# A change to a kernel

A Trainium2 kernel in raw Bass. Each change is traced through the code before it is run; then its result is given, and at the end why.

## The inputs

From the reference program:

~~~python
kernel_name = 'mk_conv_preact_d1_conv_nchw128_4cbdc0'
_drawn_inputs = setup_inputs
def setup_inputs(seed: int = 0):
    np.random.seed(seed)
    _w = jnp.asarray
    def _rec_inputs():
        import jax
        import jax.numpy as jnp
        _gk = jax.random.key(seed)
        x = -9.26e-05 + 0.9999 * jax.random.normal(jax.random.fold_in(_gk, 1), (32, 128, 96, 96), jnp.float32)
        return x
    x = _rec_inputs()
    def _L0_conv_setup():
        import jax, jax.numpy as jnp
        import numpy as np
        from jax import lax
        K = 3
        PAD = (K - 1) // 2
        def _conv1x1(x, w, b):
            return jnp.einsum('nchw,oc->nohw', x, w) + b[None, :, None, None]
        key = jax.random.key(seed)
        ks = jax.random.split(key, 8)
        N, C, H, W = (32, 128, 96, 96)
        m = 4
        Cm = C // m
        planes = 128
        x = jax.random.normal(ks[0], (N, C, H, W), jnp.float32)
        w1 = jax.random.normal(ks[1], (Cm, C), jnp.float32) * 0.05
        b1 = jax.random.normal(ks[2], (Cm,), jnp.float32) * 0.05
        wk = jax.random.normal(ks[3], (Cm,), jnp.float32) * 0.05
        bk = jax.random.normal(ks[4], (Cm,), jnp.float32) * 0.05
        b_adap = jax.random.normal(ks[5], (Cm,), jnp.float32) * 0.05
        w_fuse = jax.random.normal(ks[6], (planes, Cm), jnp.float32) * 0.05
        b_fuse = jax.random.normal(ks[7], (planes,), jnp.float32) * 0.05
        return {'x': x, 'w1': w1, 'b1': b1, 'wk': wk, 'bk': bk, 'b_adap': b_adap, 'w_fuse': w_fuse, 'b_fuse': b_fuse}
    _L0_conv_all = _L0_conv_setup()
    _L0_conv_in = {k: v for k, v in _L0_conv_all.items() if k in ('w1', 'b1', 'wk', 'bk', 'b_adap', 'w_fuse', 'b_fuse', )}
    del _L0_conv_all
    return {
        "x": x,
        "L0_conv_w1": _L0_conv_in["w1"],
        "L0_conv_b1": _L0_conv_in["b1"],
        "L0_conv_wk": _L0_conv_in["wk"],
        "L0_conv_bk": _L0_conv_in["bk"],
        "L0_conv_b_adap": _L0_conv_in["b_adap"],
        "L0_conv_w_fuse": _L0_conv_in["w_fuse"],
        "L0_conv_b_fuse": _L0_conv_in["b_fuse"],
    }
def setup_inputs(seed=0):
    import zlib
    import numpy as np
    out = dict(_drawn_inputs(seed))
    spreads = {}
    factors = {'L0_conv_b_adap': 3.937}
    for name, (base, spread) in spreads.items():
        noise = np.random.default_rng([zlib.crc32(name.encode()), seed]).standard_normal(out[name].shape)
        drawn = base * np.exp(spread * noise) if base else spread * noise
        out[name] = jnp.asarray(drawn.astype(out[name].dtype))
    for name, factor in factors.items():
        out[name] = (out[name] * factor).astype(out[name].dtype)
    return out
~~~

## The kernel

This version passes the check below.

~~~python
import numpy as np
import concourse.bass as bass
from concourse import mybir
from contextlib import ExitStack
N, C, HGT, WID = 32, 128, 96, 96
PIX = HGT * WID
CM = 32
P = 128
GROUP = C // 32
EPS = 1e-5
TAPS = 9
CHUNKS = P // CM
CROWS = HGT // CHUNKS
CPIX = CROWS * WID
FROWS, FW = CROWS + 2, WID + 2
THIRDS = 3
TPIX = PIX // THIRDS
BLK = HGT // 3
AUNITS = [(0, 5), (5, 4), (9, 4), (13, 4), (17, 4), (21, 5)]
NA = len(AUNITS)
BROWS = 4
NB = CROWS // BROWS
BPIX = BROWS * WID
BANK = 512
CU = 2 * BANK
NC = PIX // CU
NX = 4
SETS = P // 32
HEAD, REST = 0, 1
SLOTS = 4
LAST, TSLOT = 2, 3
POOL_ADDS = (4, 7)
def dve_adds(u):
    return u - sum(v < u for v in POOL_ADDS)
def conv_kernel(nc, x_d, w1_d, vec_d, wf_d, const_d, out_d):
    f32, f32r, bf16 = mybir.dt.float32, mybir.dt.float32r, mybir.dt.bfloat16
    ALU, ACT, AX = mybir.AluOpType, mybir.ActivationFunctionType, mybir.AxisListType
    ctx = ExitStack()
    with ctx:
        def sb(name, shape, dt=f32):
            return ctx.enter_context(nc.sbuf_tensor(name, shape, dt))
        def sem(name):
            return ctx.enter_context(nc.semaphore(name))
        x_sb = sb("x_sb", [P, NX, PIX])
        f_sb = sb("f_sb", [P, FROWS, FW])
        fields = [sb(f"fields{i}", [P, CPIX], f32r) for i in range(2)]
        heads = [sb(f"heads{i}", [P, BPIX], f32r) for i in range(2)]
        z_sb = sb("z_sb", [P, 2, BANK])
        squares = sb("squares", [P, TPIX // 2], bf16)
        pairs = sb("pairs", [P, TPIX // 2])
        tapw = [[sb(f"tapw{i}{h}", [P, CHUNKS * P], f32r) for h in range(2)] for i in range(2)]
        w1_sb = sb("w1_sb", [P, P])
        w1_fold = sb("w1_fold", [P, 2, P])
        wf_sb = sb("wf_sb", [P, CHUNKS, P])
        tapsel = sb("tapsel", [P, P])
        const_sb = sb("const_sb", [P, 2 * P + 6])
        group_avg = const_sb[:, 0:P]
        slotmask = const_sb[:, P:2 * P]
        restmask = const_sb[:, 2 * P:2 * P + 1]
        minus_half = const_sb[:, 2 * P + 1:2 * P + 2]
        badap_mask = const_sb[:, 2 * P + 2:2 * P + 3]
        one_half_more = const_sb[:, 2 * P + 3:2 * P + 4]
        per_pixel = const_sb[:, 2 * P + 4:2 * P + 5]
        vec_sb = sb("vec_sb", [P, 5])
        b1, wk, bk, badap, bfuse = (vec_sb[:, i:i + 1] for i in range(5))
        tapcols = sb("tapcols", [P, 3, 32])
        zbias = sb("zbias", [P, 1])
        badap0 = sb("badap0", [P, 1])
        stats = sb("stats", [P, 2, THIRDS, 3])
        pooled = sb("pooled", [P, 2, TAPS + 1])
        fbias = sb("fbias", [P, 2])
        gates = sb("gates", [P, 2, TAPS])
        warm = sb("warm", [P, 1])
        sm = sb("sm", [P, 24])
        var_eps = sb("var_eps", [P, 1])
        ab_ps = [ctx.enter_context(nc.psum_tensor(f"ab_ps{i}", [P, BANK], f32)) for i in range(3)]
        c_ps = [ctx.enter_context(nc.psum_tensor(f"c_ps{i}", [P, 2, BANK], f32)) for i in range(2)]
        small_ps = ctx.enter_context(nc.psum_tensor("small_ps", [P, BANK], f32))
        mean_ps, var_ps = small_ps[:, 0:1], small_ps[:, 1:2]
        gate_ps = small_ps[:, 2:2 + TAPS + 1]
        zb_ps = small_ps[:, 16:17]
        w_loaded = sem("w_loaded")
        warm_zeroed = sem("warm_zeroed")
        wf_zeroed = sem("wf_zeroed")
        wf_loaded = sem("wf_loaded")
        tapcols_zeroed = sem("tapcols_zeroed")
        ready_dve = sem("ready_dve")
        ready_pool = sem("ready_pool")
        zb_summed = sem("zb_summed")
        x_loaded = [[sem(f"x_loaded{b}{t}") for t in range(THIRDS)] for b in range(NX)]
        x_stored = [[sem(f"x_stored{b}{t}") for t in range(THIRDS)] for b in range(NX)]
        pairs_ready = sem("pairs_ready")
        squared = sem("squared")
        summed = sem("summed")
        maxed = sem("maxed")
        pool_step = sem("pool_step")
        mean_own = sem("mean_own")
        mean_summed = sem("mean_summed")
        mean_ready = sem("mean_ready")
        spread_own = sem("spread_own")
        var_summed = sem("var_summed")
        var_ready = sem("var_ready")
        fold_ready = sem("fold_ready")
        gates_summed = sem("gates_summed")
        fbias_ready = sem("fbias_ready")
        gates_ready = sem("gates_ready")
        tapsel_ready = sem("tapsel_ready")
        tapw_summed = sem("tapw_summed")
        tapw_head = sem("tapw_head")
        tapw_rest = sem("tapw_rest")
        ab_summed = sem("ab_summed")
        f_ready = sem("f_ready")
        edges_zeroed = sem("edges_zeroed")
        head_ready = sem("head_ready")
        fields_ready = sem("fields_ready")
        c_summed = sem("c_summed")
        c_added = sem("c_added")
        c_copied = sem("c_copied")
        c_pool_added = sem("c_pool_added")
        class Img:
            def __init__(self, it, k):
                self.it, self.k = it, k
                self.buf, self.par = k % NX, k % 2
            def __add__(self, d):
                return Img(self.it, self.k + d)
            def n(self, per, more):
                if isinstance(self.it, int):
                    return (NX * self.it + self.k) * per + more
                assert self.k * per + more > 0
                return self.it * (NX * per) + (self.k * per + more)
            def use(self, more):
                if isinstance(self.it, int):
                    return 16 * (self.it + self.k // NX + more)
                assert self.k // NX + more > 0
                return self.it * 16 + 16 * (self.k // NX + more)
            def dram(self, ap, t):
                if isinstance(self.it, int):
                    return ap[NX * self.it + self.k, :, t * TPIX:(t + 1) * TPIX]
                return ap[bass.ds(self.it * NX + self.k, 1), :, t * TPIX:(t + 1) * TPIX].rearrange(
                    "o c w -> (o c) w")
        def wait(eng, s, value):
            if not isinstance(value, int) or value > 0:
                eng.wait_ge(s, value)
        def xt(img, t):
            return x_sb[:, img.buf, t * TPIX:(t + 1) * TPIX]
        def run_slots(eng, slot, first=2):
            trips = (N - 4) // NX
            for s in range(-2, first):
                slot(Img(0, s), s)
            with eng.Fori(0, trips) as it:
                for j in range(first, first + NX):
                    slot(Img(it, j), None)
            for s in range(first + trips * NX, N + 1):
                slot(Img(0, s), s)
        def fold_at(s):
            return (3, 4, 5) if s == 0 else (2, 4, 5) if s == 1 else (0, 2, 3)
        def has(s, d):
            return s is None or 0 <= s + d < N
        block = ctx.enter_context(nc.Block())
        @block.sync
        def _(sp):
            def load(img, t):
                wait(sp, x_stored[img.buf][t], img.use(0))
                sp.dma_start(xt(img, t), img.dram(x_d, t)).then_inc(x_loaded[img.buf][t], 16)
            for n in range(2):
                for t in range(THIRDS):
                    load(Img(0, n), t)
                if n == 0:
                    sp.dma_start(const_sb[:], const_d).then_inc(w_loaded, 16)
                    sp.dma_start(vec_sb[:], vec_d).then_inc(w_loaded, 16)
                    sp.dma_start(w1_sb[:], w1_d).then_inc(w_loaded, 16)
                    sp.wait_ge(wf_zeroed, 1)
                    for q in range(CHUNKS):
                        sp.dma_start(wf_sb[q * CM:(q + 1) * CM, q, :], wf_d).then_inc(wf_loaded, 16)
            def slot(img, s):
                if has(s, 3) and (s is None or s > -2):
                    for t in range(THIRDS):
                        load(img + 3, t)
            run_slots(sp, slot, first=1)
            for img in range(N - NX, N):
                for t in range(THIRDS):
                    sp.wait_ge(x_stored[img % NX][t], 16 * (img // NX + 1))
        @block.gpsimd
        def _(pool):
            nc.gpsimd.memset(f_sb[:], 0.0).then_inc(ready_pool, 1)
            def pair(img, t):
                third = xt(img, t)
                wait(pool, x_loaded[img.buf][t], img.use(1))
                wait(pool, summed, img.n(THIRDS, t))
                nc.gpsimd.tensor_tensor(pairs[:], third[:, 0:TPIX // 2], third[:, TPIX // 2:TPIX],
                                        ALU.add).then_inc(pairs_ready, 1)
            STEPS = 15
            def then(ins, img, k):
                ins.then_inc(pool_step, 1)
                pool.wait_ge(pool_step, img.n(STEPS, k))
            def fold_means(img):
                st = stats[:, img.par]
                wait(pool, squared, img.n(6, 6))
                wait(pool, summed, img.n(THIRDS, THIRDS))
                then(nc.gpsimd.tensor_tensor(sm[:, 0:3], st[:, 0, :], st[:, 1, :], ALU.add), img, 1)
                then(nc.gpsimd.tensor_tensor(sm[:, 20:23], sm[:, 0:3], st[:, 2, :], ALU.add), img, 2)
                nc.gpsimd.tensor_tensor(sm[:, 4:5], sm[:, 20:21], per_pixel, ALU.mult).then_inc(mean_own, 1)
                then(nc.gpsimd.tensor_tensor(sm[:, 3:4], sm[:, 21:22], sm[:, 22:23], ALU.add), img, 3)
                pool.wait_ge(mean_own, img.n(1, 1))
                then(nc.gpsimd.tensor_tensor(sm[:, 5:6], sm[:, 3:4], per_pixel, ALU.mult), img, 4)
                then(nc.gpsimd.tensor_tensor(sm[:, 6:7], sm[:, 4:5], x_sb[:, img.buf, 0:1], ALU.subtract),
                     img, 5)
                then(nc.gpsimd.tensor_tensor(sm[:, 7:8], sm[:, 6:7], sm[:, 6:7], ALU.mult), img, 6)
                then(nc.gpsimd.tensor_tensor(sm[:, 8:9], sm[:, 5:6], sm[:, 7:8], ALU.subtract), img, 7)
            def fold_spread(img):
                pool.wait_ge(mean_ready, img.n(1, 1))
                then(nc.gpsimd.tensor_tensor(sm[:, 9:10], sm[:, 4:5], pooled[:, img.par, TAPS:TAPS + 1],
                                             ALU.subtract), img, 8)
                then(nc.gpsimd.tensor_tensor(sm[:, 10:11], sm[:, 9:10], sm[:, 9:10], ALU.mult), img, 9)
                nc.gpsimd.tensor_tensor(sm[:, 11:12], sm[:, 8:9], sm[:, 10:11], ALU.add
                                        ).then_inc(spread_own, 1)
            def fold_weights(img):
                pool.wait_ge(var_ready, img.n(1, 1))
                v, r0, rstd = var_eps[:], sm[:, 12:13], sm[:, 16:17]
                then(nc.gpsimd.tensor_tensor(r0, v, minus_half, ALU.pow), img, 10)
                then(nc.gpsimd.tensor_tensor(sm[:, 17:18], v, minus_half, ALU.mult), img, 11)
                then(nc.gpsimd.tensor_tensor(sm[:, 13:14], r0, r0, ALU.mult), img, 12)
                then(nc.gpsimd.tensor_tensor(sm[:, 14:15], sm[:, 13:14], sm[:, 17:18], ALU.mult), img, 13)
                then(nc.gpsimd.tensor_tensor(sm[:, 15:16], sm[:, 14:15], one_half_more, ALU.add), img, 14)
                then(nc.gpsimd.tensor_tensor(rstd, r0, sm[:, 15:16], ALU.mult), img, 15)
                wait(pool, ab_summed, (img + -2).n(NA + NB, NA))
                nc.gpsimd.tensor_tensor(w1_fold[:, img.par, :], w1_sb[:], rstd.to_broadcast([P, P]),
                                        ALU.mult).then_inc(fold_ready, 1)
            def place_gates(img):
                wait(pool, gates_ready, img.n(1, 1))
                wait(pool, tapw_summed, img.n(1, 0))
                g = gates[:, img.par, :]
                sel = tapsel[:, :].rearrange("p (c j r) -> p c j r", c=SETS, j=SLOTS)
                msk = slotmask.rearrange("p (c j r) -> p c j r", c=SETS, j=SLOTS)
                rows = 2 * CHUNKS
                nc.gpsimd.tensor_tensor(sel[:, :, 0:LAST, :], msk[:, :, 0:LAST, :],
                                        g[:, 0:TAPS - 1].rearrange("p (c j r) -> p c j r", c=SETS, r=1
                                                                   ).to_broadcast([P, SETS, LAST, rows]),
                                        ALU.mult).then_inc(tapsel_ready, 1)
                nc.gpsimd.tensor_tensor(sel[:, :, LAST, :], msk[:, :, LAST, :],
                                        g[:, TAPS - 1:TAPS].rearrange("p (c r) -> p c r", c=1
                                                                      ).to_broadcast([P, SETS, rows]),
                                        ALU.mult).then_inc(tapsel_ready, 1)
            def pool_add(img, k):
                u = POOL_ADDS[k]
                wait(pool, c_copied, img.n(len(POOL_ADDS), k + 1))
                part = x_sb[:, img.buf, u * CU:(u + 1) * CU].rearrange("p (b w) -> p b w", b=2)
                nc.gpsimd.tensor_tensor(part, z_sb[:], part, ALU.add).then_inc(c_pool_added, 1)
            def slot(img, s):
                done, fold, later = img + -1, img + 1, img + 2
                if s == -1:
                    pair(fold, 2)
                    pool.wait_ge(w_loaded, 48)
                    nc.gpsimd.tensor_tensor(badap0[:], badap, badap_mask, ALU.mult).then_inc(ready_pool, 1)
                    fold_means(fold)
                    fold_spread(fold)
                    fold_weights(fold)
                    nc.gpsimd.tensor_copy(tapsel[:], slotmask).then_inc(ready_pool, 1)
                    pool.wait_ge(ready_pool, 3)
                    pair(later, 0)
                    pair(later, 1)
                    return
                if has(s, 0):
                    place_gates(img)
                if s == 0:
                    pair(fold, 2)
                    fold_means(fold)
                    fold_spread(fold)
                    fold_weights(fold)
                    pair(later, 0)
                    return
                if s == 1:
                    pair(fold, 1)
                if has(s, 1):
                    pair(fold, 2)
                    fold_means(fold)
                if has(s, 2):
                    pair(later, 0)
                if has(s, 1):
                    fold_spread(fold)
                if has(s, -1):
                    pool_add(done, 0)
                if has(s, 1):
                    fold_weights(fold)
                if has(s, 2):
                    pair(later, 1)
                if has(s, -1):
                    pool_add(done, 1)
            run_slots(pool, slot)
        @block.scalar
        def _(act):
            act.wait_ge(warm_zeroed, 1)
            nc.scalar.activation(warm[:], warm[:], ACT.Square)
            def square(img, t, h):
                if h == 0:
                    wait(act, x_loaded[img.buf][t], img.use(1))
                wait(act, squared, img.n(2 * THIRDS, 2 * t + h))
                half = xt(img, t)[:, h * (TPIX // 2):(h + 1) * (TPIX // 2)]
                nc.scalar.activation(squares[:], half, ACT.Square, bias=x_sb[:, img.buf, 0:1], scale=-1.0,
                                     accum_out=stats[:, img.par, t, 1 + h:2 + h]).then_inc(squared, 1)
            def total(img, t):
                act.wait_ge(pairs_ready, img.n(THIRDS, t + 1))
                nc.scalar.activation(pairs[:], pairs[:], ACT.Copy,
                                     accum_out=stats[:, img.par, t, 0:1]).then_inc(summed, 1)
            def take_f(img, u):
                r, n = AUNITS[u]
                if u == 0:
                    act.wait_ge(fbias_ready, img.n(1, 1))
                act.wait_ge(ab_summed, img.n(NA + NB, u + 1))
                nc.scalar.activation(f_sb[:, r:r + n, 1:1 + WID],
                                     ab_ps[u % 3][:, 0:n * WID].rearrange("p (r w) -> p r w", w=WID),
                                     ACT.Relu, bias=fbias[:, img.par:img.par + 1]).then_inc(f_ready, 1)
            def head(img, u):
                act.wait_ge(ab_summed, img.n(NA + NB, NA + u + 1))
                wait(act, fields_ready, img.n(NB, u - 1))
                nc.scalar.activation(heads[u % 2][:], ab_ps[(NA + u) % 3][:, 0:BPIX],
                                     ACT.Copy).then_inc(head_ready, 1)
            def copy_c(img, k):
                u = POOL_ADDS[k]
                act.wait_ge(c_summed, img.n(NC, u + 1))
                wait(act, c_pool_added, img.n(len(POOL_ADDS), k))
                nc.scalar.activation(z_sb[:], c_ps[(img.k + u) % 2][:], ACT.Identity,
                                     bias=zbias[:]).then_inc(c_copied, 1)
            def store(img, t):
                u = NC // THIRDS * (t + 1)
                if u > dve_adds(u):
                    wait(act, c_pool_added, img.n(len(POOL_ADDS), u - dve_adds(u)))
                wait(act, c_added, img.n(dve_adds(NC), dve_adds(u)))
                act.dma_start(img.dram(out_d, t), xt(img, t)).then_inc(x_stored[img.buf][t], 16)
            def tap_head(img):
                act.wait_ge(tapw_summed, img.n(1, 1))
                nc.scalar.activation(tapw[img.par][HEAD][:], small_ps[:], ACT.Copy).then_inc(tapw_head, 1)
            def slot(img, s):
                done, later = img + -1, img + 2
                def takes(us):
                    if has(s, 0):
                        for u in us:
                            take_f(img, u)
                def heads_of(u):
                    if has(s, 0):
                        head(img, u)
                def squares_of(t, h):
                    if has(s, 1 if t == 2 else 2):
                        square(img + 1 if t == 2 else later, t, h)
                def totals(t):
                    if has(s, 1 if t == 2 else 2):
                        total(img + 1 if t == 2 else later, t)
                def copies(k):
                    if has(s, -1):
                        copy_c(done, k)
                def stores(t):
                    if has(s, -1):
                        store(done, t)
                if s == -1:
                    squares_of(2, 0)
                    squares_of(2, 1)
                    totals(2)
                    for t in (0, 1):
                        squares_of(t, 0)
                        squares_of(t, 1)
                    return
                if s == 0:
                    act.wait_ge(ready_dve, 3)
                    act.wait_ge(ready_pool, 1)
                    takes([0, 1])
                    total(img + 1, 0)
                    takes([2, 3])
                    squares_of(2, 0)
                    takes([4])
                    total(img + 1, 1)
                    takes([5])
                    tap_head(img)
                    squares_of(2, 1)
                    heads_of(0)
                    totals(2)
                    heads_of(1)
                    heads_of(2)
                    squares_of(0, 0)
                    heads_of(3)
                    squares_of(0, 1)
                    heads_of(4)
                    heads_of(5)
                    squares_of(1, 0)
                    squares_of(1, 1)
                    return
                if s == 1:
                    takes([0, 1, 2, 3])
                    total(img + 1, 0)
                    squares_of(2, 0)
                    takes([4, 5])
                    stores(0)
                    tap_head(img)
                    total(img + 1, 1)
                    heads_of(0)
                    copies(0)
                    squares_of(2, 1)
                    heads_of(1)
                    totals(2)
                    heads_of(2)
                    stores(1)
                    squares_of(0, 0)
                    squares_of(0, 1)
                    heads_of(3)
                    copies(1)
                    totals(0)
                    heads_of(4)
                    squares_of(1, 0)
                    squares_of(1, 1)
                    heads_of(5)
                    stores(2)
                    totals(1)
                    return
                takes([0])
                squares_of(2, 0)
                takes([1])
                squares_of(2, 1)
                takes([2, 3])
                totals(2)
                takes([4, 5])
                stores(0)
                if has(s, 0):
                    tap_head(img)
                heads_of(0)
                copies(0)
                squares_of(0, 0)
                heads_of(1)
                squares_of(0, 1)
                heads_of(2)
                stores(1)
                totals(0)
                heads_of(3)
                squares_of(1, 0)
                copies(1)
                heads_of(4)
                squares_of(1, 1)
                heads_of(5)
                stores(2)
                totals(1)
            run_slots(act, slot)
        @block.vector
        def _(dve):
            nc.vector.memset(warm[:], 0.0).then_inc(warm_zeroed, 1)
            nc.vector.memset(wf_sb[:], 0.0).then_inc(wf_zeroed, 1)
            nc.vector.memset(tapcols[:], 0.0).then_inc(tapcols_zeroed, 1)
            for bank in ab_ps:
                last = nc.vector.memset(bank[:], 0.0)
            last.then_inc(ready_dve, 1)
            def weights():
                dve.wait_ge(w_loaded, 48)
                dve.wait_ge(tapcols_zeroed, 1)
                cols = tapcols[:, :, :].rearrange("p j (l q h) -> p j l q h", l=SLOTS, q=CHUNKS)
                for j in range(3):
                    for q in range(CHUNKS):
                        rows = slice(q * CM, (q + 1) * CM)
                        nc.vector.tensor_copy(cols[rows, j, j, q, :], vec_sb[rows, 1:2].to_broadcast([CM, 2]))
                        last = nc.vector.tensor_copy(cols[rows, j, TSLOT, q, :],
                                                     vec_sb[rows, 2:3].to_broadcast([CM, 2]))
                last.then_inc(ready_dve, 1)
                dve.wait_ge(zb_summed, 1)
                nc.vector.tensor_tensor(zbias[:], zb_ps, bfuse, ALU.add).then_inc(ready_dve, 1)
                dve.wait_ge(ready_dve, 3)
            def block_max(img, k):
                t, a = k // 3, k % 3
                if a == 0:
                    wait(dve, x_loaded[img.buf][t], img.use(1))
                if k == 0:
                    wait(dve, gates_summed, img.n(1, -1))
                blocks = xt(img, t).rearrange("p (h a w) -> p h a w", h=BLK, a=3)
                nc.vector.tensor_reduce(pooled[:, img.par, k:k + 1], blocks[:, :, a, :],
                                        AX.XY, ALU.max).then_inc(maxed, 1)
            def zero_edge(img, first):
                dve.wait_ge(f_ready, img.n(NA, 1 if first else NA))
                edge = f_sb[0:CM, 0, 1:1 + WID] if first else f_sb[P - CM:P, FROWS - 1, 1:1 + WID]
                nc.vector.memset(edge, 0.0).then_inc(edges_zeroed, 1)
            def take_mean(img):
                dve.wait_ge(mean_summed, img.n(1, 1))
                nc.vector.tensor_copy(pooled[:, img.par, TAPS:TAPS + 1], mean_ps).then_inc(mean_ready, 1)
            def take_var(img):
                dve.wait_ge(var_summed, img.n(1, 1))
                nc.vector.tensor_scalar(var_eps[:], var_ps, EPS, None, ALU.add).then_inc(var_ready, 1)
            def take_gates(img):
                bias = fbias[:, img.par:img.par + 1]
                dve.wait_ge(gates_summed, img.n(1, 1))
                nc.vector.scalar_tensor_tensor(bias, gate_ps[:, TAPS:TAPS + 1], -1.0, b1, ALU.mult,
                                               ALU.add).then_inc(fbias_ready, 1)
                dve.wait_ge(fbias_ready, img.n(1, 1))
                wait(dve, tapsel_ready, (img + -2).n(2, 2))
                nc.vector.tensor_scalar(gates[:, img.par, :], gate_ps[:, 0:TAPS], bias, 0.0, ALU.add,
                                        ALU.max).then_inc(gates_ready, 1)
            def tap_rest(img):
                dve.wait_ge(tapw_head, img.n(1, 1))
                nc.vector.tensor_tensor(tapw[img.par][REST][:], small_ps[:], tapw[img.par][HEAD][:],
                                        ALU.subtract).then_inc(tapw_rest, 1)
            def split(img, u):
                dve.wait_ge(head_ready, img.n(NB, u + 1))
                nc.vector.scalar_tensor_tensor(fields[img.par][:, u * BPIX:(u + 1) * BPIX], heads[u % 2][:],
                                               restmask, ab_ps[(NA + u) % 3][:, 0:BPIX], ALU.mult,
                                               ALU.add).then_inc(fields_ready, 1)
            def add(img, u):
                dve.wait_ge(c_summed, img.n(NC, u + 1))
                part = x_sb[:, img.buf, u * CU:(u + 1) * CU].rearrange("p (b w) -> p b w", b=2)
                nc.vector.scalar_tensor_tensor(part, c_ps[(img.k + u) % 2][:], zbias[:], part, ALU.add,
                                               ALU.add).then_inc(c_added, 1)
            def slot(img, s):
                done, later = img + -1, img + 2
                def adds(us):
                    if has(s, -1):
                        for u in us:
                            add(done, u)
                def splits(u):
                    if has(s, 0):
                        split(img, u)
                def maxima(ks):
                    for k in ks:
                        if has(s, 1 if k >= 6 else 2):
                            block_max(img + 1 if k >= 6 else later, k)
                if s == -1:
                    maxima([6, 7, 8])
                    weights()
                    take_mean(img + 1)
                    take_var(img + 1)
                    maxima([0, 1])
                    take_gates(img + 1)
                    maxima([2, 3, 4, 5])
                    return
                adds([0])
                if has(s, 0):
                    zero_edge(img, True)
                maxima([6])
                adds([1, 2])
                maxima([7])
                adds([3])
                maxima([8])
                if has(s, 0):
                    tap_rest(img)
                    zero_edge(img, False)
                for u in range(NB):
                    splits(u)
                    if u in (1, 2, 4):
                        adds([4 + u])
                    if has(s, 1):
                        for step, after in zip((take_mean, take_var, take_gates), fold_at(s)):
                            if u == after:
                                step(img + 1)
                    maxima([u])
            run_slots(dve, slot)
        @block.tensor
        def _(pe):
            def bias_product():
                pe.wait_ge(wf_loaded, 16 * CHUNKS)
                pe.wait_ge(ready_pool, 2)
                nc.tensor.matmul(zb_ps, wf_sb[:, 0, :], badap0[:], start=True, stop=True
                                 ).then_inc(zb_summed, 1)
                pe.wait_ge(ready_dve, 3)
            def unit_free(img, u):
                if u >= 3 and u - 3 < NA:
                    pe.wait_ge(f_ready, img.n(NA, u - 2))
                elif u >= 3:
                    pe.wait_ge(fields_ready, img.n(NB, u - 2 - NA))
                else:
                    wait(pe, fields_ready, img.n(NB, u - 2))
            def conv_a(img, u):
                r, n = AUNITS[u]
                if u == 0:
                    pe.wait_ge(fold_ready, img.n(1, 1))
                unit_free(img, u)
                for q in range(CHUNKS):
                    lo, hi = max(CROWS * q + r - 1, 0), min(CROWS * q + r - 1 + n, HGT)
                    at = (lo - (CROWS * q + r - 1)) * WID
                    last = nc.tensor.matmul(ab_ps[u % 3][q * CM:(q + 1) * CM, at:at + (hi - lo) * WID],
                                            w1_fold[:, img.par, 0:CM], x_sb[:, img.buf, lo * WID:hi * WID],
                                            start=True, stop=True)
                last.then_inc(ab_summed, 1)
            def taps_b(img, u):
                unit_free(img, NA + u)
                pe.wait_ge(f_ready, img.n(NA, min(u + 2, NA)))
                if u == 0:
                    pe.wait_ge(edges_zeroed, img.n(2, 1))
                if u == NB - 1:
                    pe.wait_ge(edges_zeroed, img.n(2, 2))
                for j in range(3):
                    for c in range(SETS):
                        kh, kw = (2 * c + j) // 3, (2 * c + j) % 3
                        rows, first = BROWS, 0
                        if j == LAST:
                            kh, kw, rows, first = 2, 2, 1, c
                        at = BROWS * u + first + kh
                        last = nc.tensor.matmul(
                            ab_ps[(NA + u) % 3][32 * c:32 * c + 32, first * WID:(first + rows) * WID],
                            tapcols[:, j, :], f_sb[:, at:at + rows, kw:kw + WID],
                            start=(j == 0), stop=(j == LAST))
                last.then_inc(ab_summed, 1)
            def conv_c(img, u):
                if u == 0:
                    pe.wait_ge(fields_ready, img.n(NB, NB))
                    pe.wait_ge(tapw_rest, img.n(1, 1))
                if u - 2 in POOL_ADDS:
                    pe.wait_ge(c_copied, img.n(len(POOL_ADDS), POOL_ADDS.index(u - 2) + 1))
                elif u >= 2:
                    pe.wait_ge(c_added, img.n(dve_adds(NC), dve_adds(u - 1)))
                elif NC + u - 2 in POOL_ADDS:
                    wait(pe, c_copied, img.n(len(POOL_ADDS), 0))
                else:
                    wait(pe, c_added, img.n(dve_adds(NC), u - 1))
                for h in range(2):
                    a = u * CU + h * BANK
                    while a < u * CU + (h + 1) * BANK:
                        q = a // CPIX
                        b = min((q + 1) * CPIX, u * CU + (h + 1) * BANK)
                        o = a - u * CU - h * BANK
                        for part in (HEAD, REST):
                            last = nc.tensor.matmul(c_ps[(img.k + u) % 2][:, h, o:o + b - a],
                                                    tapw[img.par][part][:, q * P:(q + 1) * P],
                                                    fields[img.par][:, a - q * CPIX:b - q * CPIX],
                                                    start=(part == HEAD), stop=(part == REST))
                        a = b
                last.then_inc(c_summed, 1)
            def sum_mean(img):
                pe.wait_ge(mean_own, img.n(1, 1))
                wait(pe, gates_ready, img.n(1, 0))
                wait(pe, tapw_rest, img.n(1, 0))
                nc.tensor.matmul(mean_ps, group_avg, sm[:, 4:5], start=True, stop=True
                                 ).then_inc(mean_summed, 1)
            def sum_var(img):
                pe.wait_ge(spread_own, img.n(1, 1))
                nc.tensor.matmul(var_ps, group_avg, sm[:, 11:12], start=True, stop=True
                                 ).then_inc(var_summed, 1)
            def sum_gates(img):
                pe.wait_ge(fold_ready, img.n(1, 1))
                pe.wait_ge(maxed, img.n(THIRDS, THIRDS))
                nc.tensor.matmul(gate_ps, w1_fold[:, img.par, :], pooled[:, img.par, :], start=True,
                                 stop=True).then_inc(gates_summed, 1)
            def sum_tapw(img):
                pe.wait_ge(tapsel_ready, img.n(2, 2))
                nc.tensor.matmul(small_ps[:], tapsel[:], wf_sb[:, :, :].rearrange("p q o -> p (q o)"),
                                 start=True, stop=True).then_inc(tapw_summed, 1)
            def slot(img, s):
                done = img + -1
                def a(u):
                    if has(s, 0):
                        conv_a(img, u)
                def b(u):
                    if has(s, 0):
                        taps_b(img, u)
                def c(u):
                    if has(s, -1):
                        conv_c(done, u)
                if s == -1:
                    bias_product()
                a(0)
                a(1)
                c(0)
                a(2)
                c(1)
                a(3)
                c(2)
                a(4)
                c(3)
                a(5)
                if has(s, 0):
                    sum_tapw(img)
                for u in range(NB):
                    b(u)
                    if has(s, 1):
                        for step, after in zip((sum_mean, sum_var, sum_gates), fold_at(s)):
                            if u == after:
                                step(img + 1)
                    if u < NB - 1:
                        c(4 + u)
            run_slots(pe, slot)
def constants():
    k = np.arange(P)
    out = np.zeros((P, 2 * P + 6), np.float32)
    out[:, 0:P] = (k[:, None] // GROUP == k[None, :] // GROUP) / GROUP
    for c in range(SETS):
        for j in range(SLOTS):
            for q in range(CHUNKS):
                at = P + 32 * c + 8 * j + 2 * q
                out[q * CM:(q + 1) * CM, at:at + 2] = 1.0
    out[:, 2 * P] = -(k % 2)
    out[:, 2 * P + 1] = -0.5
    out[:, 2 * P + 2] = k < CM
    out[:, 2 * P + 3] = 1.5
    out[:, 2 * P + 4:] = 1.0 / PIX
    return out
def kernel(x, L0_conv_w1, L0_conv_b1, L0_conv_wk, L0_conv_bk, L0_conv_b_adap, L0_conv_w_fuse,
           L0_conv_b_fuse):
    import concourse.bacc as _bacc
    from concourse.bass_utils import run_bass_kernel_spmd as _run
    rep = [np.tile(np.asarray(v), CHUNKS) for v in (L0_conv_b1, L0_conv_wk, L0_conv_bk, L0_conv_b_adap)]
    arrays = {
        "x_in": np.ascontiguousarray(x).reshape(N, C, PIX),
        "w1_in": np.ascontiguousarray(np.tile(np.asarray(L0_conv_w1).T, (1, CHUNKS))),
        "vec_in": np.ascontiguousarray(np.stack([*rep, np.asarray(L0_conv_b_fuse)], axis=1)),
        "wf_in": np.ascontiguousarray(np.asarray(L0_conv_w_fuse).T),
        "const_in": constants(),
    }
    nc = _bacc.Bacc("TRN2", target_bir_lowering=False, num_devices=1)
    aps = [nc.dram_tensor(n, a.shape, mybir.dt.from_np(a.dtype), kind="ExternalInput").ap()
           for n, a in arrays.items()]
    out = nc.dram_tensor("x_out", (N, C, PIX), mybir.dt.float32, kind="ExternalOutput").ap()
    conv_kernel(nc, *aps, out)
    r = _run(nc, [arrays], core_ids=[0])
    return r.results[0]["x_out"].reshape(N, C, HGT, WID)
~~~

## The check

Each version is built for the chip and then run in the instruction-level simulator with its race detector on. The run must end, and the outputs must be finite and agree with the reference within bounds. A version can fail by a data race, a semaphore race, a deadlock, NaN or inf, wrong values, a read of memory that it has not written, or a refusal by the build. The simulator fills memory that was never written with NaN and refuses most reads of bytes that still belong to an earlier tile.

## Change 1, to the kernel above

~~~diff
--- before.py
+++ after.py
@@ -29,7 +29,8 @@
 HEAD, REST = 0, 1
 SLOTS = 4
 LAST, TSLOT = 2, 3
-POOL_ADDS = (4, 7)
+POOL_ADDS = (1, 4)
+MAXIMA_AT = ([0], [], [1], [], [], [2], [3], [4], [5], [6], [7], [8])
 def dve_adds(u):
     return u - sum(v < u for v in POOL_ADDS)
 def conv_kernel(nc, x_d, w1_d, vec_d, wf_d, const_d, out_d):
@@ -152,10 +153,14 @@
                     slot(Img(it, j), None)
             for s in range(first + trips * NX, N + 1):
                 slot(Img(0, s), s)
-        def fold_at(s):
-            return (3, 4, 5) if s == 0 else (2, 4, 5) if s == 1 else (0, 2, 3)
         def has(s, d):
             return s is None or 0 <= s + d < N
+        def fold_at(s):
+            return (9, 10, 11) if s == 0 else (6, 8, 10) if s == 1 else (2, 4, 7)
+        def tapw_at(s):
+            return max(9, fold_at(s)[2])
+        def c_unit(v):
+            return {1: 0, 2: 1, 3: 2, 4: 3, 6: 4, 7: 5, 8: 6, 9: 7, 10: 8}.get(v)
         block = ctx.enter_context(nc.Block())
         @block.sync
         def _(sp):
@@ -248,44 +253,42 @@
                 nc.gpsimd.tensor_tensor(part, z_sb[:], part, ALU.add).then_inc(c_pool_added, 1)
             def slot(img, s):
                 done, fold, later = img + -1, img + 1, img + 2
-                if s == -1:
-                    pair(fold, 2)
+                def pairs_of(t):
+                    if has(s, 2):
+                        pair(later, t)
+                if s == -2:
+                    pairs_of(0)
+                    pairs_of(1)
+                    pairs_of(2)
                     pool.wait_ge(w_loaded, 48)
                     nc.gpsimd.tensor_tensor(badap0[:], badap, badap_mask, ALU.mult).then_inc(ready_pool, 1)
+                    return
+                if s == -1:
                     fold_means(fold)
                     fold_spread(fold)
                     fold_weights(fold)
                     nc.gpsimd.tensor_copy(tapsel[:], slotmask).then_inc(ready_pool, 1)
                     pool.wait_ge(ready_pool, 3)
-                    pair(later, 0)
-                    pair(later, 1)
+                    pairs_of(0)
+                    pairs_of(1)
                     return
+                if s == 0:
+                    pair(fold, 2)
                 if has(s, 0):
                     place_gates(img)
-                if s == 0:
-                    pair(fold, 2)
+                if has(s, 1):
                     fold_means(fold)
-                    fold_spread(fold)
-                    fold_weights(fold)
-                    pair(later, 0)
-                    return
-                if s == 1:
-                    pair(fold, 1)
-                if has(s, 1):
-                    pair(fold, 2)
-                    fold_means(fold)
-                if has(s, 2):
-                    pair(later, 0)
+                pairs_of(0)
                 if has(s, 1):
                     fold_spread(fold)
                 if has(s, -1):
                     pool_add(done, 0)
                 if has(s, 1):
                     fold_weights(fold)
-                if has(s, 2):
-                    pair(later, 1)
+                pairs_of(1)
                 if has(s, -1):
                     pool_add(done, 1)
+                pairs_of(2)
             run_slots(pool, slot)
         @block.scalar
         def _(act):
@@ -340,11 +343,11 @@
                     if has(s, 0):
                         head(img, u)
                 def squares_of(t, h):
-                    if has(s, 1 if t == 2 else 2):
-                        square(img + 1 if t == 2 else later, t, h)
+                    if has(s, 2):
+                        square(later, t, h)
                 def totals(t):
-                    if has(s, 1 if t == 2 else 2):
-                        total(img + 1 if t == 2 else later, t)
+                    if has(s, 2):
+                        total(later, t)
                 def copies(k):
                     if has(s, -1):
                         copy_c(done, k)
@@ -352,10 +355,7 @@
                     if has(s, -1):
                         store(done, t)
                 if s == -1:
-                    squares_of(2, 0)
-                    squares_of(2, 1)
-                    totals(2)
-                    for t in (0, 1):
+                    for t in range(THIRDS):
                         squares_of(t, 0)
                         squares_of(t, 1)
                     return
@@ -364,78 +364,49 @@
                     act.wait_ge(ready_pool, 1)
                     takes([0, 1])
                     total(img + 1, 0)
-                    takes([2, 3])
-                    squares_of(2, 0)
-                    takes([4])
+                    takes([2, 3, 4])
                     total(img + 1, 1)
                     takes([5])
-                    tap_head(img)
-                    squares_of(2, 1)
+                    squares_of(0, 0)
                     heads_of(0)
-                    totals(2)
+                    total(img + 1, 2)
                     heads_of(1)
+                    squares_of(0, 1)
                     heads_of(2)
-                    squares_of(0, 0)
+                    squares_of(1, 0)
                     heads_of(3)
-                    squares_of(0, 1)
-                    heads_of(4)
-                    heads_of(5)
-                    squares_of(1, 0)
-                    squares_of(1, 1)
-                    return
-                if s == 1:
-                    takes([0, 1, 2, 3])
-                    total(img + 1, 0)
-                    squares_of(2, 0)
-                    takes([4, 5])
-                    stores(0)
-                    tap_head(img)
-                    total(img + 1, 1)
-                    heads_of(0)
-                    copies(0)
-                    squares_of(2, 1)
-                    heads_of(1)
-                    totals(2)
-                    heads_of(2)
-                    stores(1)
-                    squares_of(0, 0)
-                    squares_of(0, 1)
-                    heads_of(3)
-                    copies(1)
                     totals(0)
                     heads_of(4)
-                    squares_of(1, 0)
                     squares_of(1, 1)
                     heads_of(5)
-                    stores(2)
-                    totals(1)
+                    tap_head(img)
                     return
                 takes([0])
-                squares_of(2, 0)
-                takes([1])
-                squares_of(2, 1)
-                takes([2, 3])
-                totals(2)
+                squares_of(0, 0)
+                takes([1, 2])
+                copies(0)
+                takes([3])
+                squares_of(0, 1)
                 takes([4, 5])
                 stores(0)
+                totals(0)
+                heads_of(0)
+                squares_of(1, 0)
+                copies(1)
+                heads_of(1)
+                squares_of(1, 1)
+                heads_of(2)
+                totals(1)
+                stores(1)
+                heads_of(3)
+                squares_of(2, 0)
                 if has(s, 0):
                     tap_head(img)
-                heads_of(0)
-                copies(0)
-                squares_of(0, 0)
-                heads_of(1)
-                squares_of(0, 1)
-                heads_of(2)
-                stores(1)
-                totals(0)
-                heads_of(3)
-                squares_of(1, 0)
-                copies(1)
                 heads_of(4)
-                squares_of(1, 1)
+                squares_of(2, 1)
                 heads_of(5)
                 stores(2)
-                totals(1)
+                totals(2)
             run_slots(act, slot)
         @block.vector
         def _(dve):
@@ -503,46 +474,37 @@
                                                ALU.add).then_inc(c_added, 1)
             def slot(img, s):
                 done, later = img + -1, img + 2
-                def adds(us):
-                    if has(s, -1):
-                        for u in us:
-                            add(done, u)
-                def splits(u):
-                    if has(s, 0):
-                        split(img, u)
                 def maxima(ks):
-                    for k in ks:
-                        if has(s, 1 if k >= 6 else 2):
-                            block_max(img + 1 if k >= 6 else later, k)
+                    if has(s, 2):
+                        for k in ks:
+                            block_max(later, k)
+                if s == -2:
+                    maxima(range(TAPS))
+                    weights()
+                    return
                 if s == -1:
-                    maxima([6, 7, 8])
-                    weights()
                     take_mean(img + 1)
                     take_var(img + 1)
                     maxima([0, 1])
                     take_gates(img + 1)
-                    maxima([2, 3, 4, 5])
+                    maxima(range(2, TAPS))
                     return
-                adds([0])
-                if has(s, 0):
-                    zero_edge(img, True)
-                maxima([6])
-                adds([1, 2])
-                maxima([7])
-                adds([3])
-                maxima([8])
-                if has(s, 0):
-                    tap_rest(img)
-                    zero_edge(img, False)
-                for u in range(NB):
-                    splits(u)
-                    if u in (1, 2, 4):
-                        adds([4 + u])
+                for v in range(NA + NB):
+                    if has(s, 0):
+                        if v >= NA:
+                            split(img, v - NA)
+                        if v in (0, NA - 1):
+                            zero_edge(img, v == 0)
+                    u = c_unit(v)
+                    if has(s, -1) and u is not None and u not in POOL_ADDS:
+                        add(done, u)
+                    maxima(MAXIMA_AT[v])
                     if has(s, 1):
-                        for step, after in zip((take_mean, take_var, take_gates), fold_at(s)):
-                            if u == after:
+                        for step, at in zip((take_mean, take_var, take_gates), fold_at(s)):
+                            if v == at:
                                 step(img + 1)
-                    maxima([u])
+                    if has(s, 0) and v == tapw_at(s):
+                        tap_rest(img)
             run_slots(dve, slot)
         @block.tensor
         def _(pe):
@@ -618,7 +580,7 @@
             def sum_mean(img):
                 pe.wait_ge(mean_own, img.n(1, 1))
                 wait(pe, gates_ready, img.n(1, 0))
-                wait(pe, tapw_rest, img.n(1, 0))
+                wait(pe, tapw_rest, img.n(1, -1))
                 nc.tensor.matmul(mean_ps, group_avg, sm[:, 4:5], start=True, stop=True
                                  ).then_inc(mean_summed, 1)
             def sum_var(img):
@@ -630,8 +592,10 @@
                 pe.wait_ge(maxed, img.n(THIRDS, THIRDS))
                 nc.tensor.matmul(gate_ps, w1_fold[:, img.par, :], pooled[:, img.par, :], start=True,
                                  stop=True).then_inc(gates_summed, 1)
-            def sum_tapw(img):
+            def sum_tapw(img, fold):
                 pe.wait_ge(tapsel_ready, img.n(2, 2))
+                if fold:
+                    pe.wait_ge(gates_ready, img.n(1, 2))
                 nc.tensor.matmul(small_ps[:], tapsel[:], wf_sb[:, :, :].rearrange("p q o -> p (q o)"),
                                  start=True, stop=True).then_inc(tapw_summed, 1)
             def slot(img, s):
@@ -647,26 +611,19 @@
                         conv_c(done, u)
                 if s == -1:
                     bias_product()
-                a(0)
-                a(1)
-                c(0)
-                a(2)
-                c(1)
-                a(3)
-                c(2)
-                a(4)
-                c(3)
-                a(5)
-                if has(s, 0):
-                    sum_tapw(img)
-                for u in range(NB):
-                    b(u)
+                for v in range(NA + NB):
+                    if v < NA:
+                        a(v)
+                    else:
+                        b(v - NA)
+                    if c_unit(v) is not None:
+                        c(c_unit(v))
                     if has(s, 1):
-                        for step, after in zip((sum_mean, sum_var, sum_gates), fold_at(s)):
-                            if u == after:
+                        for step, at in zip((sum_mean, sum_var, sum_gates), fold_at(s)):
+                            if v == at:
                                 step(img + 1)
-                    if u < NB - 1:
-                        c(4 + u)
+                    if has(s, 0) and v == tapw_at(s):
+                        sum_tapw(img, has(s, 1))
             run_slots(pe, slot)
 def constants():
     k = np.arange(P)
~~~

### Trace

1. Hunks in order.
 - Constants: `POOL_ADDS = (1, 4)`, and new `MAXIMA_AT` (12 lists).
 - Helpers: `fold_at` is renumbered to v = 0..11; `tapw_at` and `c_unit` are new.
 - Pool `slot`: all three pairs of image 0 now run at s = -2, and `pairs_of(2)` of `later` is added at the slot's end.
 - ACT `slot`: third 2 now belongs to `later`, and the s = -1, 0, 1 and general lists are rewritten (`squared`, `summed`, `stats`).
 - DVE `slot`: one loop over v (`maxed`, `c_added`, `tapw_rest`).
 - PE: `sum_mean` waits `tapw_rest` at `img.n(1, -1)`, `sum_tapw` gains a wait on `gates_ready`, and the slot becomes one loop over v. `small_ps`, `c_ps` and `ab_ps` are touched.

2. `POOL_ADDS` arithmetic. DVE adds units 0,2,3,5,6,7,8, so `dve_adds(NC)` = 7. In `conv_c`, u=2 waits `dve_adds(1)` = 1 (unit 0), u=3 waits c_copied 1, u=4 waits 2 (unit 2), u=5 waits 3, u=6 waits c_copied 2, u=7 waits 4 (unit 5), u=8 waits 5 (unit 6). At u=0, `NC + u - 2` = 7 is no longer a pool unit, so `img.n(7, -1)` applies. That is six adds of the previous image, up to unit 7, which had the same `c_ps` parity because 9 is odd. u=1 waits all seven. Stores: t=0 needs c_added 2 and pool 1, t=1 needs 4 and 2, t=2 needs 7 and 2. All match the units they cover.

3. `MAXIMA_AT` holds 0..8 once each. `c_unit` yields 0..8 once each over v = 1,2,3,4,6,7,8,9,10. Both lists cover the work.

4. Is `small_ps` safe with the tap product late in the slot? In slot i, `sum_mean(i+1)` waits `tapw_rest` ≥ i, which means images 0..i-1 have been read out by `tap_rest`; the tap product of i itself comes later, at v=9. `sum_tapw` with fold waits `gates_ready` ≥ i+2, so DVE has finished reading gate_ps of i+1, and mean and var were read before that. The added wait closes the overwrite. For s=0 the fold is at 9,10,11 and the tap product at 11, issued after `sum_gates` on PE and after `take_gates` on DVE. Image 31 has no fold and needs none.

5. Prologue at s = -2. ACT has no special list for -2, so the general list runs with only has(s, 2) true: six squares and three totals of image 0. Pool's `pair(0,1)` waits summed 1 and `pair(0,2)` waits summed 2, both supplied. `badap0` follows, so ready_pool reaches 2. DVE does nine maxima, then `weights()`, which waits `zb_summed`; PE gives it in `bias_product` from its slot -1 after ready_pool 2. No cycle appears. Afterwards squared = 6, summed = 3, pairs_ready = 3.

6. s = -1. ACT: `for t in range(THIRDS)` squares all six halves of image 1, so squared = 12. No totals run here. Pool folds image 0, then `pair(1,0)` (needs summed 3) and `pair(1,1)` (needs summed 4, which comes from ACT's slot 0). The gates of image 0 come from PE and DVE.

7. s = 0, ACT list after the diff, with `later` = image 2: takes 0,1; `total(img + 1, 0)`; takes 2,3,4; `total(img + 1, 1)`; take 5; `squares_of(0, 0)`; head 0; `total(img + 1, 2)`; head 1; `squares_of(0, 1)`; head 2; `squares_of(1, 0)`; head 3; `totals(0)`; head 4; `squares_of(1, 1)`; head 5; `tap_head(img)`; return. Image 1's totals are complete: summed goes 3 to 6, then `totals(0)` of image 2 makes 7. Squares of image 2 are (0,0),(0,1),(1,0),(1,1), so squared goes 12 to 16.

8. Does slot 0 itself finish? Pool: `pair(fold, 2)` waits summed 5, then `place_gates(0)`, and `fold_means(1)` waits squared 12 and summed 6, all supplied before ACT's head 1. `pairs_of(0)` then feeds `totals(0)`. `fold_spread` needs DVE's v=9 `take_mean`, reached after head 3; `fold_weights` needs v=10, reached after head 4. PE at v=11 gets fold_ready, DVE takes gates, and the tap product lets `tap_head` run. So ACT can leave slot 0.

9. Who performs `square(2, 2, 0)`, `square(2, 2, 1)`, `total(2, 1)` and `total(2, 2)`? In the old code, slot 1's own list did these four for its `img + 1`, image 2: `total(img + 1, 1)`, `squares_of(2, ...)` and `totals(2)`, with third 2 mapped to `img + 1`. The diff removes the `if s == 1:` branch and remaps the helpers to `square(later, t, h)` and `total(later, t)` for every t. In slot 1, `later` is image 3. Slot 0's list has no `squares_of(2, ...)`, no `totals(1)` and no `totals(2)`. So nothing in the printed code does these four.

10. Follow it into slot 1 on ACT. `takes([0])` waits fbias_ready 2, which DVE's slot 0 `take_gates(1)` supplies, and the first conv_a unit. Next is `squares_of(0, 0)` for image 3: `wait(act, squared, img.n(2 * THIRDS, 2 * t + h))` is 3·6 + 0 = 18. Only `square` increments `squared`, only ACT calls it, and it stands at 16. ACT waits there for ever.

11. The other side agrees. Pool in slot 0 does `pair(2, 1)` (needs summed 7, met), then `pairs_of(2)` waits `summed` ≥ 2·3+2 = 8. `summed` stays at 7, because `total` is only called on ACT. Pool hangs as well. PE then stops at slot 1's v=2: `sum_mean(2)` needs mean_own 3, which Pool's slot 1 `fold_means` would give.

12. Does some earlier access race? Square of image 2 rewrites `stats` parity 0 after take 0, whose fbias_ready wait follows Pool's `fold_means(0)` through fold_ready. `pooled` parity is guarded by block_max's wait on gates_summed. `sum_gates` waits `maxed` only to 3 per image, yet all nine maxima now precede `take_mean` by a slot on DVE, and fold_ready depends on that. SP reloads wait for x_stored. Nothing earlier opens.

13. Steady slots would balance: six squares and three totals per slot for `later`. The shortfall lies only in the unrolled slot 0, which does four squares and one total of image 2. The stall needs no particular timing: ACT asks for 18 with 16 ever available, and Pool asks for 8 with 7. The forecast is a deadlock in slots 0 and 1, ahead of any wrong number reaching the output.

Verdict before the run: it deadlocks (chance of passing: 2 in 100).

### Result

The version deadlocked.

~~~text
DeadlockException: Deadlock detected!
simulate(): machine quiescent with 63 timeline(s) still parked — deadlock:
  core 0 I-1840: parked on SemWait { wait: SyncWait { sync_type: semaphore, id: 156, ant_name: Some("c_summed"), wait_mode: sem_ge_imm, wait_value: Some(4), wait_reg: None }, receive_overhead_ns: 7 }
  core 0 I-2504: parked on SemWait { wait: SyncWait { sync_type: semaphore, id: 152, ant_name: Some("f_ready"), wait_mode: sem_ge_imm, wait_value: Some(8), wait_reg: None }, receive_overhead_ns: 29 }
[cut]
~~~

## Trying a fix

Steps 9 and 10: ACT stops after `takes([0])`, so `f_ready` is 7; PE's `conv_a(1, 4)` needs 8, and DVE's `add(0, 3)` needs `c_summed` 4 of 3. Slot 0 must finish image 2; then slot 1's late fold, a second cycle, can use the steady places.

~~~diff
--- before.py
+++ after.py
@@ -157,5 +157,5 @@
             return s is None or 0 <= s + d < N
         def fold_at(s):
-            return (9, 10, 11) if s == 0 else (6, 8, 10) if s == 1 else (2, 4, 7)
+            return (9, 10, 11) if s == 0 else (2, 4, 7)
         def tapw_at(s):
             return max(9, fold_at(s)[2])
@@ -380,5 +380,9 @@
                     squares_of(1, 1)
                     heads_of(5)
+                    squares_of(2, 0)
+                    totals(1)
                     tap_head(img)
+                    squares_of(2, 1)
+                    totals(2)
                     return
                 takes([0])
~~~

Slot 0 now ends with `squared` 18 and `summed` 9; `totals(1)` follows head 4, which frees Pool's fold of image 1. With `take_mean` at v=6, slot 1 would lock: `stores(0)` needs `pool_add`, which follows `fold_spread`, while v=6 first needs head 0. At v=2 the mean precedes every split. The main risk is a further ordering fault that the early stall hid; the traced waits show none. Chance of passing: 88 in 100.

The patched version passed the check.

The pass bears out the four calls and the `fold_at` line together; neither hunk ran alone, nor did the patched version on a chip. It cures the fault and gives up slot 1's late fold. "Slot 0 must finish image 2" is too strong: slot 1 could make the calls before `squares_of(0, 0)`. "A second cycle" is loose: the first fault is four missing calls, not a cycle. The phrase also leaves out another cycle, also removed: `tap_head(1)`, `sum_tapw(1)`, `take_gates(2)`, `split(1, 4)`, head 4.

## Why change 1 failed

A semaphore that no instruction will raise is waited on for ever; a chip would hang too. Waits between in-order lists must also form no cycle. The Trainium skill's page "Debugging Trainium Hangs" names an unsatisfiable set of dependencies or semaphore waits among the usual causes of a kernel's hang. Before the change the `if s == 1:` branch finished image 2, `stores(0)` covered no Pool unit, and `sum_tapw` stood at v=5, ahead of the splits and without a wait on the next image's gates.

The trace in hindsight. The forecast was right, with the right cause. Steps 7, 9 and 10 decided it, and their counts hold when recounted.

One sentence of step 11 is false: "PE then stops at slot 1's v=2: `sum_mean(2)` needs mean_own 3". `fold_at(1)` is `(6, 8, 10)`, and PE parks earlier, at v=4, as the message shows. Step 4's "at v=9" for the tap product is wrong for slot 1, where `tapw_at(1)` is `max(9, 10)`, so v=10; its finding on `small_ps` still holds.

The trace tested slot 0 for cycles in step 8 but never walked slot 1 past the stall, so it missed two latent cycles there. No run showed them. The patched version has neither: its fold in slot 1 is at v=2, 4 and 7, and the tap product at v=9. No step rested on left-out lines.

To carry over. When a software-pipelined slot's special branch is removed and its helpers are remapped to another image, sum each image's calls over the unrolled slots against the semaphore totals that the next slot waits for. Then walk the newly general slot for cycles between the engines' in-order lists.
